# A change to a kernel

A Trainium2 kernel in raw Bass. Each change is traced through the code before it is run; then its result is given, and at the end why.

## The inputs

From the reference program:

~~~python
kernel_name = 'mk_cond_resid_d2_seqx_r2_36115d'
_drawn_inputs = setup_inputs
def setup_inputs(seed: int=0):
    np.random.seed(seed)
    _w = jnp.asarray
    def _rec_inputs():
        import jax
        import jax.numpy as jnp
        _rk = jax.random.key(seed)
        x = -7.109e-05 + 0.9999 * jax.random.normal(jax.random.fold_in(_rk, 1), (32, 128, 1024), jnp.float32)
        _lenS = 128 - jax.random.randint(jax.random.fold_in(_rk, 7), (32,), 0, max(1, 128 // 4) + 1, jnp.int32)
        _lenS2 = 128 - jax.random.randint(jax.random.fold_in(_rk, 8), (32,), 0, max(1, 128 // 4) + 1, jnp.int32)
        itok_B_1_198 = jax.random.randint(jax.random.fold_in(_rk, 11), (32,), 1, 199, jnp.int32)
        cond_1 = jax.random.uniform(jax.random.fold_in(_rk, 12), (32, 1), jnp.float32, 0.0, 1.37214)
        return (x, itok_B_1_198, cond_1)
    x, itok_B_1_198, cond_1 = _rec_inputs()
    def _L0_cond_setup():
        import jax, jax.numpy as jnp
        import numpy as np
        B, C, T = (128, 128, 1024)
        S, D = (200, 128)
        key = jax.random.key(seed)
        k1, k2, k3 = jax.random.split(key, 3)
        x = jax.random.normal(k1, (B, C, T), dtype=jnp.float32)
        conditions = jax.random.randint(k2, (B,), 0, S, dtype=jnp.int64)
        weights = jax.random.normal(k3, (S, C, D), dtype=jnp.float32) / jnp.sqrt(jnp.float32(C))
        return {'x': x, 'conditions': conditions, 'weights': weights}
    _L0_cond_all = _L0_cond_setup()
    _L0_cond_in = {k: v for k, v in _L0_cond_all.items() if k in ('weights',)}
    del _L0_cond_all
    def _L1_cond_setup():
        import jax, jax.numpy as jnp
        import numpy as np
        B, S, D_MODEL, NHEAD = (4, 1024, 1024, 16)
        HEAD_DIM = D_MODEL // NHEAD
        key = jax.random.key(seed)
        ks = jax.random.split(key, 6)
        scale = 1.0 / np.sqrt(D_MODEL)
        return {'hidden_states': jax.random.normal(ks[0], (B, S, D_MODEL), dtype=jnp.float32), 'attention_precision': jax.random.uniform(ks[1], (B, 1, 1), dtype=jnp.float32, minval=0.5, maxval=2.0), 'Wq': jax.random.normal(ks[2], (D_MODEL, D_MODEL), dtype=jnp.float32) * scale, 'Wk': jax.random.normal(ks[3], (D_MODEL, D_MODEL), dtype=jnp.float32) * scale, 'Wv': jax.random.normal(ks[4], (D_MODEL, D_MODEL), dtype=jnp.float32) * scale, 'Wo': jax.random.normal(ks[5], (D_MODEL, D_MODEL), dtype=jnp.float32) * scale}
    _L1_cond_all = _L1_cond_setup()
    _L1_cond_in = {k: v for k, v in _L1_cond_all.items() if k in ('Wq', 'Wk', 'Wv', 'Wo')}
    del _L1_cond_all
    return {'x': x, 'itok_B_1_198': itok_B_1_198, 'cond_1': cond_1, 'L0_cond_weights': _L0_cond_in['weights'], 'L1_cond_Wq': _L1_cond_in['Wq'], 'L1_cond_Wk': _L1_cond_in['Wk'], 'L1_cond_Wv': _L1_cond_in['Wv'], 'L1_cond_Wo': _L1_cond_in['Wo']}
def setup_inputs(seed=0):
    import zlib
    import numpy as np
    out = dict(_drawn_inputs(seed))
    spreads = {}
    factors = {}
    for name, (base, spread) in spreads.items():
        noise = np.random.default_rng([zlib.crc32(name.encode()), seed]).standard_normal(out[name].shape)
        drawn = base * np.exp(spread * noise) if base else spread * noise
        out[name] = jnp.asarray(drawn.astype(out[name].dtype))
    for name, factor in factors.items():
        out[name] = (out[name] * factor).astype(out[name].dtype)
    return out
~~~

## The kernel

This version passes the check below. Parts that the changes do not touch are left out, as marked.

~~~python
from contextlib import ExitStack
import numpy as np
import concourse.bass as bass
from concourse import mybir
B, S, D, H, HD = 32, 128, 1024, 16, 64
GB = 4
NG = B // GB
T = GB * S
DC = D // 128
NC = 4
NW = 200
NEG = -3.0e38
NGRP = 2 * NG
STEPS = 64
PAIR = 28
# ... lines 16 to 29 left out
    def put(self, t, item):
        self.due.setdefault(round(t * TICK), []).append(item)
    def __call__(self, tick):
        return self.due.get(tick, ())
def cond_attention(nc, x, idx, cond, w0, wq, wk, wv, wo, mask_d, ident_d, out):
    f32, f32r, i32 = mybir.dt.float32, mybir.dt.float32r, mybir.dt.int32
    ACT, ALU, AX = mybir.ActivationFunctionType, mybir.AluOpType, mybir.AxisListType.X
    pe, act, dve, pool, sp = nc.tensor, nc.scalar, nc.vector, nc.gpsimd, nc.sync
# ... lines 38 to 46 left out
    with ExitStack() as ctx:
        def sb(name, shape, dt=f32, where=ctx):
            return where.enter_context(nc.sbuf_tensor("t_" + name, shape, dt))
        def pb(name):
            return ctx.enter_context(nc.psum_tensor("p_" + name, [128, 512], f32))
        def sem(name):
            return ctx.enter_context(nc.semaphore(name))
        ident = sb("ident", [128, 128])
        mask = sb("mask", [128, 128])
        beta = sb("beta", [128, B])
# ... lines 57 to 59 left out
        XH = [sb("XH0", [128, DC, T], f32r)]
        XL = [sb("XL0", [128, DC, T], f32r)]
# ... lines 62 to 65 left out
        with ExitStack() as early:
            for n in range(3):
                slot(n, early)
            with nc.sbuf_tensor("t_W0a", [128, DC, 512], f32) as tile:
                W0 = [tile]
            slot(3, early)
# ... lines 72 to 75 left out
        with ExitStack() as early:
            slot(4, early)
            with nc.sbuf_tensor("t_W0b", [128, DC, 512], f32) as tile:
                W0.append(tile)
            slot(5, early)
        XH.append(sb("XH1", [128, DC, T], f32r))
        XL.append(sb("XL1", [128, DC, T], f32r))
        with ExitStack() as early:
            slot(6, early)
        with nc.sbuf_tensor("t_Y1", [128, DC, 256], f32) as tile:
            Y1 = tile
        with nc.sbuf_tensor("t_VV0", [128, GB, 8, 128], f32r) as tile:
            VV = [tile]
        VH = [sb("VH0", [128, GB, 512], f32r)]
        with nc.sbuf_tensor("t_R1", [128, 2, D], f32) as tile:
            R1 = tile
        VL = [sb("VL0", [128, GB, 512], f32r)]
        with ExitStack() as early:
            SH = sb("SH", [128, 4, 512], f32r, early)
            SL = sb("SL", [128, 4, 512], f32r, early)
        with ExitStack() as early:
            BH = sb("BH", [128, 4, 512], f32r, early)
            BL = sb("BL", [128, 4, 512], f32r, early)
# ... lines 99 to 102 left out
        with ExitStack() as early:
            XR = sb("XR", [128, DC, 256], f32, early)
            with nc.sbuf_tensor("t_TS1", [128, 4, 512], f32) as tile:
                TS = [None, tile]
            GA = sb("GA", [128, 3, 512], f32, early)
            SUM = sb("SUM", [128, 3, 512], f32, early)
            VR = sb("VR", [128, 4, 512], f32, early)
            with nc.sbuf_tensor("t_TS0", [128, 4, 512], f32) as tile:
                TS[0] = tile
            PR = [sb(f"PR{n}", [128, 512], f32, early) for n in range(2)]
            PRH = sb("PRH", [128, 512], f32r, early)
            TT = sb("TT", [128, 2, DC, 32], f32, early)
            XT = [sb(f"XT{n}", [128, D], f32, early) for n in range(3)]
            xh = [sb(f"xh{n}", [128, 512], f32r, early) for n in range(2)]
            xl = [sb(f"xl{n}", [128, 512], f32r, early) for n in range(2)]
            wr = [sb(f"wr{n}", [128, 128], f32, early) for n in range(4)]
            wh = sb("wh", [128, 128], f32r, early)
            wl = sb("wl", [128, 128], f32r, early)
# ... lines 121 to 127 left out
        WEL = sb("WEL", [128, 4, 512], f32r)
        PT = sb("PT", [128, GB, 256])
        xr = [sb(f"xr{n}", [128, D]) for n in range(2)]
# ... lines 131 to 140 stand in the diff
        PTL = sb("PTL", [128, GB, 256], f32r)
        AT = sb("AT", [128, 2, 2, 128])
        AC = sb("AC", [128, 2, 2, 128])
# ... lines 144 to 147 left out
        PJ = [pb(f"PJ{n}") for n in range(3)]
        SC = [pb("SC0"), pb("SC1")]
        PV2 = ctx.enter_context(nc.psum_tensor("p_PV", [128, 2, 512], f32))
        PV = [PV2[:, 0, :], PV2[:, 1, :]]
        LP = pb("LP")
        pe_q, pe_k, pe_v, pe_o = sem("q_block"), sem("k_block"), sem("v_block"), sem("o_block")
        pe_sc, pe_pv = sem("scores"), sem("values")
        pe_a, pe_b = sem("l0_product"), sem("l0_turned")
        act_w, dve_w = sem("w_high"), sem("w_low")
        act_q, dve_q = sem("q_high"), sem("q_low")
        act_k, dve_k = sem("k_high"), sem("k_low")
# ... lines 159 to 161 left out
        act_X, act_XR, dve_X, dve_XR = sem("x_high"), sem("x_raw"), sem("x_low"), sem("x_raw_rest")
# ... lines 163 to 165 left out
        pe_P, act_r, dve_g = sem("v_product"), sem("v_first_product"), sem("v_gathered")
        act_p, dve_p, s_p = sem("qk_high"), sem("qk_low"), sem("store_qk")
        l_p = [sem(f"load_qk{n}") for n in range(2)]
# ... lines 169 to 181 stand in the diff
        l_XH = [sem(f"load_xh{n}") for n in range(2)]
        l_XL = [sem(f"load_xl{n}") for n in range(2)]
        l_V = [sem(f"load_v{n}") for n in range(2)]
# ... lines 185 to 200 left out
        step_at, sc_at, pv_at = At(), At(), At()
        mask_at, exp_at, recip_at, norm_at, turn_at, move_at, half_at, ptl_at, other_at, own_at, at_at = (At() for _ in range(11))
# ... lines 203 to 207 left out
        order, bank_of, before = [], {}, {}
        def block(kind, item):
            bank_of[kind, item] = len(order) % 3
# ... lines 211 to 272 left out
        for p in range(2, NP):
            t = T_SEV + PAIR * (p - 2)
# ... lines 275 to 285 left out
        for p in range(2, NP):
            t = T_SEV + PAIR * (p - 2)
# ... lines 288 to 308 left out
        for m in range(16):
            t = T_SEV + PAIR * (2 + m // 2) + (10.5, 23.25)[m % 2]
# ... lines 311 to 317 left out
        for j in range(NGRP):
            t0 = T_ATT + STEPS * j
            for c in range(NC):
                n = 4 * j + c
                for i, kind in enumerate("qk"):
                    block(kind, n)
# ... lines 324 to 351 stand in the diff
                    other_at.put(v + 0.75, P)
                    own_at.put(own, P)
                    at_at.put(own + 1.25, P)
# ... lines 355 to 388 left out
                             (6, 26.5, 26.5), (4, 38.5, 38.5), (7, 46, 46)):
            O_fetch.put(T_END + high, (k, 0))
            O_fetch.put(T_END + low, (k, 1))
# ... lines 392 to 398 stand in the diff
                S_add.put(early + (1, 3, 7, 12)[i], (q, i))
            for i in range(7):
                A_high.put(early + (1, 2, 3, 5.5, 6.5, 10, 15)[i], (q, i))
                A_low.put(early + (2, 3, 4, 6.5, 7.5, 11, 16.5)[i], (q, i))
# ... lines 403 to 424 left out
        def x1_stores(z):
            return sum(x_slot(k) == z for k in range(B))
        XHP, XLP = ([t[:].rearrange("p d t -> p (d t)").rearrange("p (b d t) -> p b d t", b=2, d=DC) for t in ts] for ts in (XH, XL))
# ... lines 428 to 431 left out
        opening_banks = [LP, PV[1], SC[1], PV[0], SC[0]]
        def l0_bank(bb, h):
            return opening_banks[(2 * bb + h) % 5] if bb < GB else (LP, PV[1])[h]
# ... lines 435 to 476 left out
        def wait_x_free(engine, bb):
# ... lines 478 to 484 left out
            if turned_by_dve(bb - 2):
                engine.wait_ge(dve_X, 2 * (bb - 2) + 2)
# ... lines 487 to 489 left out
        def v_operand(p, i):
            if i in (0, 2, 5):
                k, b = {0: (0, 0), 2: (1, 0), 5: (1, 1)}[i]
                return tuple(x_place(t, 2 * p + b, slice(4 * k, 4 * k + 4)) for t in (XHP, XLP))
            s = S_ORDER[{1: 0, 3: 1, 4: 2, 6: 3}[i]]
            return four(SH[:, s, :]), four(SL[:, s, :])
        def v_bank(p, i):
            which = (0, 1, 0, 1, 2, 1, 2)[i]
            return (SC[0], SC[1], PV[0])[which] if p % 2 else PJ[which]
# ... lines 499 to 517 left out
        def operand(q, i):
            if q % 2:
                halves = XH[1][:, i, :], XL[1][:, i, :]
            elif i < 4:
                halves = VH[1][:, i, :], VL[1][:, i, :]
# ... lines 523 to 529 stand in the diff
        def p_tile(n):
            return PT if n % 2 == 0 else PT2 if n < 58 else xr[1][:].rearrange("p (i q) -> p i q", i=4)
        def v_high(tile, u):
            return tile[:, u].rearrange("p (a b) (c e) -> p a (b c) e", b=2, c=2)[:, :, 0:4:3, :]
# ... lines 534 to 549 left out
        def p_bank(q, i):
            which = (0, 1, 0, 1, 2, 1, 2)[i]
            return PJ[which] if q % 2 else (LP, SC[0], SC[1])[which]
        def y_half(q, k):
            if q % 2:
                return Y1[:, 4 * k:4 * k + 4, :].rearrange("p d (b s) -> p d b s", b=2)
            return (PP[:].rearrange("p u h k -> p (u h k)"), PT[:].rearrange("p u k -> p (u k)"))[k].rearrange("p (d b s) -> p d b s", d=4, b=2)
# ... lines 557 to 585 left out
            return sum(x_at_(k) == x_at_(j) for k in range(1, j + 1) if k != NG)
        def pe_wait_bank(kind, item):
            old = before[kind, item]
            if old is None:
# ... lines 590 to 596 stand in the diff
                pe.wait_ge(act_v, i + 1)
            else:
                pe.wait_ge(dve_out, i + 1)
        def three(bank, lh, ll, rh, rl, first, last, goes_on=False):
            pe.matmul(bank, lh, rh, start=first, stop=False, skip_group_check=goes_on)
            pe.matmul(bank, lh, rl, start=False, stop=False, skip_group_check=goes_on)
            return pe.matmul(bank, ll, rh, start=False, stop=last, skip_group_check=goes_on)
        def pe_plain_v(n, d):
# ... lines 605 to 609 left out
            if half == 0 and d % 4 == 0:
                pe.wait_ge(dve_X, 2 * b + d // 4 + 1)
            wh_, wl_ = wv_tile(8 * half + d)
            mm = three(PJ[bank_of["v", n]][:], x_place(XHP, b, d), x_place(XLP, b, d), wh_, wl_, d == 0, d == DC - 1)
            if d == DC - 1:
                mm.then_inc(pe_v, 1)
        def pe_step(kind, item, d):
# ... lines 617 to 642 left out
            mm = three(PJ[bank_of[kind, item]][:], lh, ll, x_chunk(XHP, z, d), x_chunk(XLP, z, d), d == 0, d == DC - 1)
            if d == DC - 1 and kind == "q":
                mm.then_inc(pe_q, 1)
            elif d == DC - 1:
                mm.then_inc(pe_k, 1)
        def pe_v_wait(p, i):
            k = p - 2
            if i in (0, 2, 5):
                pe.wait_ge(dve_X, 4 * p + {0: 1, 2: 2, 5: 4}[i])
# ... lines 652 to 666 left out
        def pe_v_step(p, i, d):
            if d == 0:
                pe_v_wait(p, i)
            lh, ll = v_operand(p, i)
# ... lines 671 to 686 stand in the diff
            P = U // 2
            if z == 0:
                pe.wait_ge(pool_pt, P + 1)
# ... lines 690 to 693 left out
            for h in range(2):
                moving = PS[:, 2 * u + h].rearrange("p a q -> p (a q)")
                mm = pe.matmul(PV2[:, z, 256 * h:256 * h + 256], VV[j % 2][:, u, 2 * c + h, :], moving, start=True, stop=True)
            mm.then_inc(pe_pv, 1)
        def pe_l0_a(bb, h):
            bank = l0_bank(bb, h)
            if bb < GB:
                pe.wait_ge(pool_wl, bb + 1)
                pe.wait_ge(dve_xl, 2 * bb + h + 1)
                if l0_bank_before(bb, h):
                    pe.wait_ge(dve_X, l0_bank_before(bb, h))
            else:
# ... lines 706 to 710 left out
                else:
                    pe.wait_ge(dve_X, l0_bank_before(bb, h))
                    if bb > GB and h == 1:
                        pe.wait_ge(dve_XR, raw_done(dve, bb - 1, 1))
            three(bank[:], wh[:], wl[:], xh[h][:], xl[h][:], True, True).then_inc(pe_a, 1)
        def pe_l0_b(bb, h):
            bank = l0_bank(bb, h)
            pe.wait_ge(act_x1, 2 * bb + h + 1)
            if bb == 0 and h == 0:
                pe.wait_ge(l_ident, 16)
            for k in range(4):
                tt = h * 4 + k
                mm = pe.transpose(bank[:, k * 128:(k + 1) * 128], x_tile(bb)[:, tt * 128:(tt + 1) * 128], ident[:])
            mm.then_inc(pe_b, 1)
        def pe_out_step(tick):
# ... lines 726 to 736 left out
            cols = slice(b * 128, (b + 1) * 128)
            rh, rl = wo_tile(quarter)
            mm = three(PJ[bank_of["o", o]][:], XH[1][:, row, cols], XL[1][:, row, cols], rh[:, d % 4, :], rl[:, d % 4, :], d == 0, d == DC - 1)
            if d == DC - 1:
                mm.then_inc(pe_o, 1)
        def pe_product(q, i):
# ... lines 743 to 757 left out
            for d in range(4):
                mm = three(bank[:], lh[:, d], ll[:, d], rh[:, d], rl[:, d], i in (0, 1, 4) and d == 0, d == 3, i in (2, 3, 5, 6))
            mm.then_inc(pe_R, 1)
        def pe_zeros(n):
            pe.wait_ge(pool_z, 1)
# ... lines 763 to 811 left out
        def act_x_high(bb, h):
# ... lines 813 to 822 left out
            act.activation(x_place(XHP, bb, slice(h * 4, h * 4 + 4)), raw_x(p, b, h), ACT.Copy).then_inc(act_X, 1)
        def act_sum_high(p, i):
# ... lines 825 to 830 left out
            act.activation(four(SH[:, s, :]), x_sum(s), ACT.Copy).then_inc(act_S, 1)
        def act_v_out(n):
# ... lines 833 to 841 left out
            act.activation(v_slot(n), bank[:], ACT.Copy).then_inc(act_v, 1)
# ... lines 843 to 845 left out
        def act_program():
            for tick in range(T_START * TICK, (T_OUT + 4) * TICK):
                for bb in l0_wh(tick):
# ... lines 849 to 851 left out
                    act.activation(wh[:], wr[bb % 4][:], ACT.Copy).then_inc(act_wh, 1)
                for bb, h in l0_xh(tick):
                    act_x_halves(bb, h)
                for bb, h in l0_x1(tick):
                    act.wait_ge(pe_a, 2 * bb + h + 1)
                    act.activation(x_tile(bb)[:, h * 512:(h + 1) * 512], l0_bank(bb, h)[:], ACT.Copy).then_inc(act_x1, 1)
                for p in r_at(tick):
# ... lines 859 to 864 left out
                    act.activation(GA[:, 0, :], v_bank(p, 0)[:], ACT.Copy).then_inc(act_r, 1)
                for bb, h in l0_X(tick):
                    act_X_half(bb, h)
                for bb, h in l0_move(tick):
# ... lines 869 to 871 left out
                    for i, j in moves(bb, h, act):
                        act.activation(move_to(bb, i, j), move_from(i, j), ACT.Copy).then_inc(act_XR, 1)
# ... lines 874 to 879 left out
                for j, u in v_split(tick):
# ... lines 881 to 885 left out
                    act.activation(v_high(VV[j % 2], u), by_heads(VX[:, u, :]), ACT.Copy).then_inc(act_vh, 1)
                for wi in w_high(tick):
                    act.wait_ge(l_wv[wv_load(wi)], 16 if wi < DC else 32)
                    act.activation(wv_tile(wi)[0], W0[wi // 8][:, wi % 8, :], ACT.Copy).then_inc(act_w, 1)
                for c, i in T_high(tick):
                    act.wait_ge(dve_T, 4 * c + i + 1)
                    act.wait_ge(dve_w, 16)
                    act.activation(WSH[T_SLOT[i]][:, c, :], raw_wv(c)[T_PLACE[i]], ACT.Copy).then_inc(act_T, 1)
                for m in p_split(tick):
# ... lines 895 to 898 left out
                    act.activation(high, raw, ACT.Copy).then_inc(act_p, 1)
                for n in kh_ev(tick):
                    act.wait_ge(pe_k, n + 1)
                    if n:
                        act.wait_ge(pe_sc, 4 * n)
                    else:
                        act.wait_ge(pool_z, 3)
# ... lines 906 to 912 stand in the diff
                        act.wait_ge(pe_sc, 4 * n)
# ... lines 914 to 920 stand in the diff
                    for h in range(2):
                        act.activation(PP[:, u, h, :], PP[:, u, h, :], ACT.Exp, bias=st[:, 0, u, h:h + 1],
                                       scale=1.0, accum_out=st[:, 1, u, h:h + 1]).then_inc(act_e, 1)
# ... lines 924 to 926 left out
                for P in half_at(tick):
                    n = P // 2
                    act.wait_ge(l_P, 160 * (n + 1))
                    if n:
                        act.wait_ge(pe_pv, 4 * n)
                    act.activation(p_half(P, 0), p_raw(P), ACT.Copy).then_inc(act_pt, 1)
                for P in other_at(tick):
# ... lines 934 to 937 left out
                    act.activation(AC[0:64, k], PV2[64:128, :, 0:128], ACT.Copy).then_inc(act_c, 1)
                    act.activation(AC[64:128, k], PV2[0:64, :, 256:384], ACT.Copy).then_inc(act_c, 1)
                for y in y_high(tick):
                    act.wait_ge(l_y, 16 * (y + 1))
                    act.wait_ge(pe_k, 4 * (NGRP - 1))
                    act.activation(XH[1][:, :, y * 128:(y + 1) * 128], y_piece(y), ACT.Copy).then_inc(act_Y, 1)
                for c, k in O_split(tick):
# ... lines 945 to 953 left out
                    act.activation(OH[:], wo_rows(O_PLACE[k]), ACT.Copy).then_inc(act_O, 1)
                for q, i in A_high(tick):
# ... lines 956 to 965 left out
                    act.activation(operand(q, i)[0], raw_operand(q, i), ACT.Copy).then_inc(act_A, 1)
                for q in f_at(tick):
# ... lines 968 to 973 left out
                    act.activation(LATE[:, 0, :], p_bank(q, 0)[:], ACT.Copy).then_inc(act_f, 1)
        def dve_turn(P):
            n, k = divmod(P, 2)
            dve.wait_ge(pool_n, P + 1)
            if n == 0:
# ... lines 979 to 984 stand in the diff
            dve.transpose(turned(n)[:, :, 4 * k:4 * k + 4, :], pp).then_inc(dve_t, 1)
        def dve_X_half(bb, h):
            p, b = divmod(bb, 2)
            k = p - 2
            chunks = slice(h * 4, h * 4 + 4)
# ... lines 990 to 994 left out
            dve.tensor_tensor(x_place(XLP, bb, chunks), bank, x_place(XHP, bb, chunks).bitcast(f32), ALU.subtract).then_inc(dve_X, 1)
# ... lines 996 to 1002 left out
        def dve_gather(p, i):
# ... lines 1004 to 1006 left out
            if i == 0:
# ... lines 1008 to 1010 left out
                dve.tensor_tensor(GA[:, 1, :], bank, GA[:, 0, :], ALU.add).then_inc(dve_g, 1)
            elif i == 1:
                dve.tensor_tensor(GA[:, 2, :], bank, GA[:, 0, :], ALU.add).then_inc(dve_g, 1)
            else:
# ... lines 1015 to 1018 left out
                dve.tensor_tensor(v_slot(n), bank, GA[:, (2, 0, 1)[i - 2], :], ALU.add).then_inc(dve_g, 1)
        def dve_program():
            dve.wait_ge(l_ix, 16)
            dve.tensor_scalar(ix2[:], ix[:], 0, NW, ALU.is_lt, ALU.mult).then_inc(dve_ix, 1)
            dve.wait_ge(dve_ix, 1)
            dve.tensor_tensor(ix[:], ix[:], ix2[:], ALU.add).then_inc(dve_ix, 1)
            dve.wait_ge(dve_ix, 2)
# ... lines 1026 to 1032 stand in the diff
                        continue
                    dve.wait_ge(act_xh, 2 * bb + h + 1)
                    dve.tensor_tensor(xl[h][:], x_tile(bb)[:, h * 512:(h + 1) * 512], xh[h][:].bitcast(f32), ALU.subtract).then_inc(dve_xl, 1)
                for p, i in g_at(tick):
# ... lines 1037 to 1054 left out
                for bb, h in x_low(tick):
                    p, b = divmod(bb, 2)
                    dve.wait_ge(act_X, 2 * bb + h + 1)
                    chunks = slice(h * 4, h * 4 + 4)
                    dve.tensor_tensor(x_place(XLP, bb, chunks), raw_x(p, b, h), x_place(XHP, bb, chunks).bitcast(f32), ALU.subtract).then_inc(dve_X, 1)
                for p, i in S_low(tick):
                    s = S_ORDER[i]
                    dve.wait_ge(act_S, 4 * (p - 2) + i + 1)
                    dve.tensor_tensor(four(SL[:, s, :]), x_sum(s), four(SH[:, s, :]).bitcast(f32), ALU.subtract).then_inc(dve_S, 1)
                for wi in w_low(tick):
                    high, low = wv_tile(wi)
                    dve.wait_ge(act_w, wi + 1)
                    dve.tensor_tensor(low, W0[wi // 8][:, wi % 8, :], high.bitcast(f32), ALU.subtract).then_inc(dve_w, 1)
                for c, i in T_add(tick):
# ... lines 1069 to 1074 left out
                    dve.tensor_tensor(raw[T_PLACE[i]], raw[left], raw[right], ALU.subtract).then_inc(dve_T, 1)
                for c, i in T_low(tick):
                    dve.wait_ge(act_T, 4 * c + i + 1)
                    high, low = WSH[T_SLOT[i]][:, c, :], WSL[T_SLOT[i]][:, c, :]
                    dve.tensor_tensor(low, raw_wv(c)[T_PLACE[i]], high.bitcast(f32), ALU.subtract).then_inc(dve_TL, 1)
                for m in p_split(tick - TICK):
                    raw, high, low = qk_piece(m)
                    dve.wait_ge(act_p, m + 1)
                    dve.tensor_tensor(low, raw, high.bitcast(f32), ALU.subtract).then_inc(dve_p, 1)
# ... lines 1084 to 1107 stand in the diff
                    dve.tensor_reduce(st[:, 0, u, :], PP[:, u], AX, ALU.max, negate=True).then_inc(dve_m, 1)
                for P in recip_at(tick):
                    u = 2 * (P % 2)
                    dve.wait_ge(act_e, 4 * P + 4)
                    dve.reciprocal(st[:, 2, u:u + 2, :], st[:, 1, u:u + 2, :]).then_inc(dve_r, 1)
                for P in turn_at(tick):
                    dve_turn(P)
                for P in own_at(tick):
                    k = P % 2
                    dve.wait_ge(act_c, 2 * P + 2)
                    if P >= 2 * (4 * NGRP - 1):
                        dve.wait_ge(pe_sc, GB * 64)
                    elif P >= 2:
                        dve.wait_ge(s_at[k], 16 * (P // 2))
                    for h in range(2):
                        r = slice(64 * h, 64 * h + 64)
                        both = PV2[r, :, 256 * h:256 * h + 256].rearrange("p u (a q) -> p u q a", a=2)
                        dve.tensor_reduce(at_tile(P)[r], both, AX, ALU.add).then_inc(dve_M, 1)
                for c, k in O_split(tick - TICK):
# ... lines 1127 to 1130 left out
                    dve.tensor_tensor(OL[:], wo_rows(O_PLACE[k]), OH[:].bitcast(f32), ALU.subtract).then_inc(dve_O, 1)
                for q, i in A_low(tick):
                    dve.wait_ge(act_A, 7 * q + i + 1)
                    ah, al = operand(q, i)
                    dve.tensor_tensor(al, raw_operand(q, i), ah.bitcast(f32), ALU.subtract).then_inc(dve_A, 1)
                for q, i in c_at(tick):
                    dve.wait_ge(pe_R, 7 * q + i + 2)
                    bank = p_bank(q, i + 1)[:]
                    if i == 0:
# ... lines 1140 to 1144 left out
                        dve.tensor_tensor(LATE[:, 1, :], bank, LATE[:, 0, :], ALU.add).then_inc(dve_c, 1)
                    elif i == 2:
                        if q == 0:
                            dve.wait_ge(s_out[2], 32)
                        dve.tensor_tensor(LATE[:, 2, :], bank, LATE[:, 0, :], ALU.add).then_inc(dve_c, 1)
                    else:
# ... lines 1151 to 1155 left out
                        dve.tensor_tensor(x1_half(q, b, half), bank, x1_half(q, b, half), ALU.add).then_inc(dve_c, 1)
                if T_END * TICK <= tick < T_PAIR * TICK and tick % (DC * TICK) == DC * TICK - 1:
# ... lines 1158 to 1160 left out
                    dve.tensor_tensor(out_tile(o), PJ[bank_of["o", o]][:], out_tile(o), ALU.add).then_inc(dve_out, 1)
        def pool_x_sum(p, i):
            k = p - 2
            a11, a12, a21, a22 = raw_x(p, 0, 0), raw_x(p, 0, 1), raw_x(p, 1, 0), raw_x(p, 1, 1)
            if i == 0:
# ... lines 1166 to 1170 left out
                pool.tensor_tensor(x_sum(0), a21, a22, ALU.add).then_inc(pool_Z, 1)
            elif i == 1:
                pool.wait_ge(pool_Z, 4 * k + 1)
                pool.tensor_tensor(x_sum(1), x_sum(0), a11, ALU.subtract).then_inc(pool_Z, 1)
            elif i == 2:
                pool.wait_ge(pool_Z, 4 * k + 2)
                if turned_by_dve(2 * p + 1):
                    pool.wait_ge(dve_X, 4 * p + 3)
                pool.tensor_tensor(x_sum(2), a11, a21, ALU.subtract).then_inc(pool_Z, 1)
            else:
                if k:
                    pool.wait_ge(dve_S, 4 * (k - 1) + 4)
                pool.tensor_tensor(x_sum(3), a12, x_sum(1), ALU.subtract).then_inc(pool_Z, 1)
        def pool_program():
            pool.memset(PRH[:].bitcast(f32), 0.0).then_inc(pool_z, 1)
            for tick in range(T_START * TICK, (T_OUT + 4) * TICK):
                if tick == (T_ATT - 20) * TICK:
                    pool.wait_ge(pe_b, products_turned(B, -1))
                    pool.wait_ge(dve_tt, half_turns(B, -1))
# ... lines 1190 to 1197 stand in the diff
                    pool.wait_ge(dve_g, 5 * (NP - 2))
                    pool.memset(PT2[:], 0.0).then_inc(pool_z, 1)
                if tick == (T_END - 76) * TICK:
                    pool.wait_ge(dve_O, 32)
                    pool.memset(xr[1][:], 0.0).then_inc(pool_z, 1)
                for bb in l0_wi(tick):
                    pool.wait_ge(l_w0[bb % 4], 16 * (bb // 4 + 1))
                    if bb == 0:
                        pool.wait_ge(l_ident, 16)
                    pool.tensor_tensor(wr[bb % 4][:], wr[bb % 4][:], ident[:], ALU.add).then_inc(pool_wi, 1)
                for bb in l0_wl(tick):
                    pool.wait_ge(act_wh, bb + 1)
                    pool.tensor_tensor(wl[:], wr[bb % 4][:], wh[:].bitcast(f32), ALU.subtract).then_inc(pool_wl, 1)
                for bb, h in l0_xl(tick):
# ... lines 1212 to 1214 left out
                    pool.tensor_tensor(xl[h][:], x_tile(bb)[:, h * 512:(h + 1) * 512], xh[h][:].bitcast(f32), ALU.subtract).then_inc(pool_xl, 1)
                for p, i in Z_add(tick):
                    pool_x_sum(p, i)
                for j, u in v_split(tick):
                    pool.wait_ge(act_vh, GB * j + u + 1)
                    pool.tensor_tensor(v_low(VV[j % 2], u), by_heads(VX[:, u, :]), v_high(VV[j % 2], u).bitcast(f32), ALU.subtract).then_inc(pool_vl, 1)
                for P in norm_at(tick):
                    u = 2 * (P % 2)
                    pool.wait_ge(dve_r, P + 1)
                    pp = PP[:, u:u + 2].rearrange("p u h k -> p (u h) k")
                    r = st[:, 2, u:u + 2, :].rearrange("p u h -> p (u h)").unsqueeze(2).to_broadcast([128, 4, 128])
                    pool.tensor_tensor(pp, pp, r, ALU.mult).then_inc(pool_n, 1)
                for P in ptl_at(tick):
                    pool.wait_ge(act_pt, P + 1)
                    pool.tensor_tensor(p_half(P, 1), p_raw(P), p_half(P, 0).bitcast(f32), ALU.subtract).then_inc(pool_pt, 1)
                for P in at_at(tick):
                    pool.wait_ge(dve_M, 2 * P + 2)
                    pool.tensor_tensor(at_tile(P), at_tile(P), AC[:, P % 2], ALU.add).then_inc(pool_at, 1)
                for y in y_low(tick):
                    cols = slice(y * 128, (y + 1) * 128)
                    pool.wait_ge(act_Y, y + 1)
                    pool.tensor_tensor(XL[1][:, :, cols], y_piece(y), XH[1][:, :, cols].bitcast(f32), ALU.subtract).then_inc(pool_Y, 1)
                for c, k in O_add(tick):
# ... lines 1238 to 1241 left out
                    pool.tensor_tensor(wo_rows(O_PLACE[k]), wo_rows(left), wo_rows(right), ALU.subtract).then_inc(pool_T, 1)
                for q, i in S_add(tick):
                    (a11, a21), (a12, a22) = ([y_half(q, k)[:, :, b, :] for b in range(2)] for k in range(2))
                    if i == 0:
# ... lines 1246 to 1248 left out
                        else:
                            pool.wait_ge(s_O, 32 * 32)
                            pool.wait_ge(l_P, 160 * 64)
                        pool.tensor_tensor(sums(0), a21, a22, ALU.add).then_inc(pool_S, 1)
                    elif i == 1:
                        pool.wait_ge(pool_S, 4 * q + 1)
                        pool.tensor_tensor(sums(1), sums(0), a11, ALU.subtract).then_inc(pool_S, 1)
                    elif i == 2:
                        pool.wait_ge(pool_S, 4 * q + 2)
                        pool.tensor_tensor(a21, a11, a21, ALU.subtract).then_inc(pool_S, 1)
                    else:
                        if q == 0:
                            pool.wait_ge(pool_at, 2 * 64)
                        pool.tensor_tensor(sums(3), a12, sums(1), ALU.subtract).then_inc(pool_S, 1)
                for q, i in x_at(tick):
# ... lines 1264 to 1269 left out
                    pool.tensor_tensor(x1_half(q, b, half), x1_half(q, b, half), LATE[:, i, :], ALU.add).then_inc(pool_x, 1)
# ... lines 1271 to 1353 left out
        def sp_load_X(j, i):
# ... lines 1355 to 1363 left out
            low, cols = i % 2, slice(1024 * (i // 2), 1024 * (i // 2) + 1024)
            to = (XH, XL)[low][z][:].bitcast(f32).rearrange("p d t -> p (d t)")[:, cols]
            sp.dma_start(to, (xth_d, xtl_d)[low][g][:, cols]).then_inc((l_XH, l_XL)[low][z], 16)
        def sp_load_V(j, k):
# ... lines 1368 to 1373 left out
            cols = slice(1024 * k, 1024 * k + 1024)
# ... lines 1375 to 1389 left out
        def sp_move_p(n):
# ... lines 1391 to 1395 left out
            if n == 59:
                sp.wait_ge(pool_z, 6)
            for i in range(4):
                for j in range(i + 1):
                    src = turned(n)[32 * i:32 * i + 32, j].rearrange("a u q -> a (u q)")
                    sp.dma_start(p_tile(n)[32 * j:32 * j + 32, i, :], src).then_inc(l_P, 16)
# ... lines 1402 to 1418 left out
        def sp_store_wo(c, k):
            m, cols = 8 * c + k, slice(c * 512, (c + 1) * 512)
            sp.wait_ge(act_O, m + 1)
            sp.dma_start(woh_d[k][:, cols], OH[:].bitcast(f32)).then_inc(s_O, 16)
            sp.wait_ge(dve_O, m + 1)
            sp.dma_start(wol_d[k][:, cols], OL[:].bitcast(f32)).then_inc(s_O, 16)
# ... lines 1425 to 1435 left out
        def sp_load_pair(q):
# ... lines 1437 to 1443 left out
            done = NG + 2 + q // 2
            sp_wait_at(done)
# ... lines 1446 to 1460 left out
        def sp_program():
            sp.dma_start(ix[:], idx).then_inc(l_ix, 16)
            sp_load_x(0)
            sp.dma_start(ident[:], ident_d).then_inc(l_ident, 16)
# ... lines 1465 to 1475 left out
            sp_load_x(3)
            sp_load_w0(3)
            for wi in range(8, 16):
# ... lines 1479 to 1486 stand in the diff
                    sp_load_w0(bb)
                for c in T_load(tick):
                    sp_load_sums(c)
# ... lines 1490 to 1509 left out
                for n in move_at(tick):
                    sp_move_p(n)
                for P in at_at(tick):
                    n, k = divmod(P, 2)
                    j, c = divmod(n, NC)
                    t0 = (j // NG * NC + c) * T + 256 * k
# ... lines 1516 to 1575 left out
~~~

## The check

Each version is built for the chip and then run in the instruction-level simulator with its race detector on. The run must end, and the outputs must be finite and agree with the reference within bounds. A version can fail by a data race, a semaphore race, a deadlock, NaN or inf, wrong values, a read of memory that it has not written, or a refusal by the build. The simulator fills memory that was never written with NaN and refuses most reads of bytes that still belong to an earlier tile.

## Change 1, to the kernel above

~~~diff
--- before.py
+++ after.py
@@ -131,10 +131,8 @@
         PP = sb("PP", [128, GB, 2, 128])
         with nc.sbuf_tensor("t_LATE", [128, 4, 512], f32) as tile:
             LATE = tile
-        KH = sb("KH", [128, GB, 256], f32r)
-        KL = sb("KL", [128, GB, 256], f32r)
-        QH = sb("QH", [128, T], f32r)
-        QL = sb("QL", [128, T], f32r)
+        KM = [sb(f"KM{h}", [128, GB, 256], f32r) for h in range(2)]
+        QM = [sb(f"QM{h}", [128, T], f32r) for h in range(2)]
         with nc.sbuf_tensor("t_PS", [128, 8, 2, 128], f32r) as tile:
             PS = tile
         PTH = sb("PTH", [128, GB, 256], f32r)
@@ -169,13 +167,14 @@
         l_W = [[sem(f"load_wq_wk{n}_{part}") for part in range(3)] for n in range(4)]
         l_W1 = sem("load_first_columns")
         act_Y, pool_Y = sem("y_high"), sem("y_low")
+        dve_l = sem("s_low_masked")
         dve_s, dve_m, act_e, dve_r = sem("masked"), sem("row_max"), sem("exp"), sem("row_recip")
         pool_n, dve_t = sem("normed"), sem("p_turned")
         act_pt, pool_pt, l_P = sem("pt_high"), sem("pt_low"), sem("load_pt")
         act_c, dve_M, pool_at = sem("at_other_rows"), sem("at_own_rows"), sem("at_out")
         dve_out = sem("out_row")
         dve_ix, dve_beta, pool_z = sem("index"), sem("beta"), sem("zeroed")
-        l_ix, l_ident, l_mask, l_cond = sem("load_ix"), sem("load_ident"), sem("load_mask"), sem("load_cond")
+        l_ix, l_ident, l_const = sem("load_ix"), sem("load_ident"), sem("load_mask_and_cond")
         l_x = [sem(f"load_x{n}") for n in range(4)]
         l_w0 = [sem(f"load_w0_{n}") for n in range(4)]
         l_wv = [sem(f"load_wv_chunk{n}") for n in range(12)]
@@ -324,28 +323,27 @@
                     for d in range(DC):
                         step_at.put(t0 + 16 * c + 8 * i + d, (kind, n, d))
                 done = t0 + 16 * c + 8
-                late = 2.5 if n else 0
+                late = 5 if n else 0
                 q_ev.put(done + late, n)
                 ql_ev.put(done + late + 1, n)
                 done += 8
                 kh_ev.put(done + 0.25, n)
                 kl_ev.put(done + 1, n)
-                a = done + 5
+                a = done + 7
                 for u in range(GB):
-                    k = u // 2
-                    sc_at.put(a + k, GB * n + u)
-                    mask_at.put(a + 1 + 2 * k, GB * n + u)
-                    exp_at.put(a + (2, 3, 4, 5)[u], GB * n + u)
-                move_at.put(a + 10, n)
+                    sc_at.put(a + (0, 0.5, 1, 3.5)[u], GB * n + u)
+                    mask_at.put(a + (1, 2, 3, 4.75)[u], GB * n + u)
+                    exp_at.put(a + (2.25, 3.25, 4.25, 6)[u], GB * n + u)
+                move_at.put(a + 10.25, n)
                 for k in range(2):
                     P = 2 * n + k
-                    recip_at.put(a + 4 + 2 * k, P)
-                    norm_at.put(a + 4.25 + 2 * k, P)
-                    turn_at.put(a + 7.5 + 1.5 * k, P)
+                    recip_at.put(a + (5, 7)[k], P)
+                    norm_at.put(a + (5.25, 7.25)[k], P)
+                    turn_at.put(a + (8, 9.75)[k], P)
                     last = n == 4 * NGRP - 1
-                    half_at.put(a + (20 if last else 25.25) + 0.5 * k, P)
-                    ptl_at.put(a + (20.75 if last else 26) + 1.5 * k, P)
-                    v = a + (27.25 + 3.25 * k if last else 29 + 4.5 * k)
+                    half_at.put(a + (22.5 if last else 25.25) + 0.5 * k, P)
+                    ptl_at.put(a + (23.25 if last else 26) + 1.5 * k, P)
+                    v = a + (29.25 + 3.25 * k if last else 29 + 4.5 * k)
                     own = v + (1.75 if n >= 4 * NGRP - 2 else (1.75, 8.5)[k])
                     for z in range(2):
                         pv_at.put(v, 2 * P + z)
@@ -392,7 +390,7 @@
         yp_load, xp_load, S_add, A_high, A_low, R_at, f_at, c_at, x_at, o_store = (At() for _ in range(10))
         for q in range(NPAIR):
             t = T_PAIR + PAIR * q
-            early = t - PAIR
+            early = t - PAIR + (5 if q == 0 else 0)
             yp_load.put(T_END + (24, 24.25)[q] if q < 2 else t - PAIR - 8, q)
             xp_load.put(t + 5 if q == 0 else t - PAIR + 8, q)
             for i in range(4):
@@ -523,7 +521,7 @@
             elif i < 6:
                 halves = tuple(t[:, 2 * (i - 4):2 * (i - 4) + 2, :].rearrange("p u s -> p (u s)") for t in (PTH, PTL))
             else:
-                halves = QH[:], QL[:]
+                halves = QM[0][:], QM[1][:]
             return tuple(four(h) for h in halves)
         def turned(n):
             return TB[:] if n < 58 else WR[:].rearrange("p a (b c) -> p (a b) c", b=2).rearrange("p j (u q) -> p j u q", u=8)
@@ -590,7 +588,7 @@
                 return
             kind, i = old
             if kind == "q":
-                pe.wait_ge(dve_q, i + 1)
+                pe.wait_ge(dve_q, 2 * i + 2)
             elif kind == "k":
                 pe.wait_ge(dve_k, 2 * i + 2)
             elif kind == "v":
@@ -671,16 +669,24 @@
             mm = three(v_bank(p, i)[:], lh[:, d], ll[:, d], WSH[i][:, d, :], WSL[i][:, d, :], i in (0, 1, 4) and d == 0, d == 3, i in (2, 3, 5, 6))
             if d == 3:
                 mm.then_inc(pe_P, 1)
+        def s_bank(U):
+            return (SC[0], SC[1], LP)[U % 3][:].rearrange("p (h l k) -> p h l k", h=2, l=2)
         def pe_scores(U):
             n, u = divmod(U, GB)
             cols = slice(u * 128, (u + 1) * 128)
             if u == 0:
                 pe.wait_ge(dve_k, 2 * n + 2)
+                pe.wait_ge(act_k, 4 * n + 4)
             if U == 0:
                 pe.wait_ge(act_v, 2 * GB + NP - 2)
                 pe.wait_ge(dve_g, 5 * (NP - 2))
-            z = u // 2
-            three(SC[z][:, 256 * (u % 2):256 * (u % 2) + 256], QH[:, cols], QL[:, cols], KH[:, u, :], KL[:, u, :], True, True).then_inc(pe_sc, 1)
+            if U == 2:
+                pe.wait_ge(dve_X, 2 * B)
+            if U >= 3:
+                pe.wait_ge(dve_s, U - 2)
+            for h in range(2):
+                mm = pe.matmul(s_bank(U)[:, h].rearrange("p l k -> p (l k)"), QM[h][:, cols], KM[h][:, u, :], start=True, stop=True)
+            mm.then_inc(pe_sc, 1)
         def pe_values(U):
             n, u, z = U // GB, U % GB, U % 2
             j, c = divmod(n, NC)
@@ -906,7 +912,9 @@
                     pj = PJ[bank_of["k", n]][:].rearrange("p (b s) -> p b s", b=GB)
                     for h in range(2):
                         r = slice(64 * h, 64 * h + 64)
-                        act.activation(KH[r, :, 128 * h:128 * h + 128], pj[r], ACT.Copy).then_inc(act_k, 1)
+                        other = slice(64 - 64 * h, 128 - 64 * h)
+                        act.activation(KM[h][r, :, 0:128], pj[r], ACT.Copy).then_inc(act_k, 1)
+                        act.activation(KM[h][other, :, 0:128], pj[r], ACT.Copy).then_inc(act_k, 1)
                 for n in q_ev(tick):
                     act.wait_ge(pe_q, n + 1)
                     if n:
@@ -914,7 +922,9 @@
                     else:
                         for z in range(3):
                             act.wait_ge(s_x1[z], 16 * x1_stores(z))
-                    act.activation(QH[:], PJ[bank_of["q", n]][:], ACT.Copy).then_inc(act_q, 1)
+                    for h in range(2):
+                        r = slice(64 * h, 64 * h + 64)
+                        act.activation(QM[h][r], PJ[bank_of["q", n]][r, :], ACT.Copy).then_inc(act_q, 1)
                 for U in exp_at(tick):
                     u = U % GB
                     act.wait_ge(dve_m, U + 1)
@@ -979,6 +989,7 @@
                 dve.wait_ge(dve_g, 5 * (NP - 2))
             elif n == 58:
                 dve.wait_ge(s_O, 32 * 32)
+                dve.wait_ge(l_P, 160 * n)
             elif k == 0:
                 dve.wait_ge(l_P, 160 * n)
             pp = PP[:, 2 * k:2 * k + 2].rearrange("p u h (j c) -> p j (u h) c", j=4)
@@ -1026,7 +1037,7 @@
             dve.tensor_scalar(ix2[:], ix[:], 0, NW - 1, ALU.max, ALU.min).then_inc(dve_ix, 1)
             for tick in range(T_START * TICK, (T_OUT + 4) * TICK):
                 if tick == 8 * TICK:
-                    dve.wait_ge(l_cond, 16)
+                    dve.wait_ge(l_const, 32)
                     dve.tensor_scalar(beta[:], beta[:], 4.0, HD ** -0.5, ALU.min, ALU.mult).then_inc(dve_beta, 1)
                 for bb, h in l0_xl(tick):
                     if bb >= GB:
@@ -1084,24 +1095,28 @@
                 for n in kl_ev(tick):
                     pj = PJ[bank_of["k", n]][:].rearrange("p (b s) -> p b s", b=GB)
                     for h in range(2):
-                        r, k = slice(64 * h, 64 * h + 64), slice(128 * h, 128 * h + 128)
-                        dve.wait_ge(act_k, 2 * n + h + 1)
-                        dve.tensor_tensor(KL[r, :, k], pj[r], KH[r, :, k].bitcast(f32), ALU.subtract).then_inc(dve_k, 1)
+                        r = slice(64 * h, 64 * h + 64)
+                        dve.wait_ge(act_k, 4 * n + 2 * h + 2)
+                        dve.tensor_tensor(KM[h][r, :, 128:256], pj[r], KM[h][r, :, 0:128].bitcast(f32), ALU.subtract).then_inc(dve_k, 1)
                 for n in ql_ev(tick):
-                    dve.wait_ge(act_q, n + 1)
-                    dve.tensor_tensor(QL[:], PJ[bank_of["q", n]][:], QH[:].bitcast(f32), ALU.subtract).then_inc(dve_q, 1)
+                    for h in range(2):
+                        r, other = slice(64 * h, 64 * h + 64), slice(64 - 64 * h, 128 - 64 * h)
+                        dve.wait_ge(act_q, 2 * n + h + 1)
+                        dve.tensor_tensor(QM[h][other], PJ[bank_of["q", n]][r, :], QM[h][r].bitcast(f32), ALU.subtract).then_inc(dve_q, 1)
                 for U in mask_at(tick):
                     n, u = divmod(U, GB)
                     bb = GROUP[n // NC] * GB + u
+                    dve.wait_ge(pe_sc, U + 1)
+                    if U == 0:
+                        dve.wait_ge(l_const, 32)
+                        dve.wait_ge(dve_beta, 1)
                     if n and u == 0:
                         dve.wait_ge(dve_t, 2 * n)
-                    dve.wait_ge(pe_sc, GB * n + 2 * (u // 2) + 2)
-                    if U == 0:
-                        dve.wait_ge(l_mask, 16)
-                        dve.wait_ge(dve_beta, 1)
-                    dve.scalar_tensor_tensor(
-                        out=PP[:, u], in0=SC[u // 2][:, 256 * (u % 2):256 * (u % 2) + 256].rearrange("p (h k) -> p h k", h=2), scalar=beta[:, bb:bb + 1],
-                        in1=mask[:].unsqueeze(1).to_broadcast([128, 2, 128]), op0=ALU.mult, op1=ALU.add).then_inc(dve_s, 1)
+                    dve.scalar_tensor_tensor(out=PP[:, u], in0=s_bank(U)[:, :, 1], scalar=beta[:, bb:bb + 1],
+                                             in1=mask[:].unsqueeze(1).to_broadcast([128, 2, 128]), op0=ALU.mult, op1=ALU.add).then_inc(dve_l, 1)
+                    dve.wait_ge(dve_l, U + 1)
+                    dve.scalar_tensor_tensor(out=PP[:, u], in0=s_bank(U)[:, :, 0], scalar=beta[:, bb:bb + 1],
+                                             in1=PP[:, u], op0=ALU.mult, op1=ALU.add).then_inc(dve_s, 1)
                 for U in mask_at(tick):
                     u = U % GB
                     dve.wait_ge(dve_s, U + 1)
@@ -1190,8 +1205,8 @@
                     pool.wait_ge(s_p, 32 * 16)
                     for z in range(3):
                         pool.wait_ge(s_x1[z], 16 * x1_stores(z))
-                    pool.memset(KH[:].bitcast(f32), 0.0).then_inc(pool_z, 1)
-                    pool.memset(KL[:].bitcast(f32), 0.0).then_inc(pool_z, 1)
+                    pool.memset(KM[0][:].bitcast(f32), 0.0).then_inc(pool_z, 1)
+                    pool.memset(KM[1][:].bitcast(f32), 0.0).then_inc(pool_z, 1)
                 if tick == (T_ATT - 8) * TICK:
                     pool.wait_ge(dve_S, 4 * (NP - 2))
                     pool.memset(PT[:], 0.0).then_inc(pool_z, 1)
@@ -1479,8 +1494,8 @@
                 sp_load_wv(wi)
             for tick in range(T_START * TICK, (T_OUT + 4) * TICK):
                 if tick == 0:
-                    sp.dma_start(mask[:], mask_d).then_inc(l_mask, 16)
-                    sp.dma_start(beta[:], cond.to_broadcast([128, B])).then_inc(l_cond, 16)
+                    sp.dma_start(mask[:], mask_d).then_inc(l_const, 16)
+                    sp.dma_start(beta[:], cond.to_broadcast([128, B])).then_inc(l_const, 16)
                 for bb in l0_load(tick):
                     sp_load_x(bb)
                 for bb in l0_w(tick):
~~~

### Trace

1. Hunks in order.
 - KH, KL, QH, QL become KM[0..1] and QM[0..1].
 - `l_mask`, `l_cond` merge into `l_const`; `dve_l` is new.
 - Attention ticks move (`late`, `a`, score, mask, exp, move, recip, norm, turn, last half/ptl/v).
 - `early` of q 0 moves by 5.
 - `operand(q, 6)` names QM.
 - The PE bank wait on `dve_q` becomes 2i+2.
 - `s_bank` rotates SC0, SC1, LP; `pe_scores` is two matmuls.
 - ACT makes four K copies and two Q copies; DVE makes two Q lows.
 - `dve_turn` at n 58 gains an `l_P` wait.
 - The mask becomes two DVE instructions.
 - Pool memsets, the constant loads and the beta wait follow the renames.

2. Space. KH, KL were 4 KiB per partition each, QH, QL 2 KiB each. KM is 2 x 4 KiB, QM 2 x 2 KiB, in the same order, so every address after them stays. The freed LATE (8 KiB) still lies exactly over the first two. Semaphores: minus two, plus two; the total stays.

3. Arithmetic. For h=0, r is 0:64 and other is 64:128. `KM[0][r, :, 0:128]` and `KM[0][other, :, 0:128]` both hold K high; columns 128:256 hold K low on r and the memset zero on other. `QM[0]` holds Q high on r and Q low on other. One matmul over 128 partitions gives columns 0:128 = QhKh + QlKh, columns 128:256 = QhKl + 0. These are the same three products as before. For h=1 the halves swap consistently. Nothing in the printed attention code writes the zero block before the last scores, so it survives for the scores of all 64 chunks.

4. Output shape. `s_bank(U)[:, h]` flattens l,k to 256 contiguous fp32, so h=0 takes bytes 0..1023 and h=1 1024..2047 of one 2 KiB bank. The h=1 `start=True` clears the bank's written bits; does that hurt h=0? The Trainium skill's PSUM page says bits are cleared and data is not, and h=0 never accumulates again. Closed.

5. K counts. ACT raises `act_k` four times per chunk. DVE waits 4n+2h+2: n=0 gives 2, 4; n=63 gives 254, 256. Each count covers both copies of that head. While ACT reads `pj[64:128]` for h=1, DVE reads `pj[0:64]`; the PSUM page lets different quadrants of one bank be accessed together. PE waits `act_k` 4n+4 and `dve_k` 2n+2.

6. Q counts. The printed Q copy hunk must increment for `dve.wait_ge(act_q, 2 * n + h + 1)` to be met. Quoted from the diff, the line is `act.activation(QM[h][r], PJ[bank_of["q", n]][r, :], ACT.Copy).then_inc(act_q, 1)`: two per chunk, 2n+1 and 2n+2. DVE raises `dve_q` twice, and the bank wait is 2i+2. Quadrants are again disjoint between ACT's h=1 and DVE's h=0. Does PE see Q low ready, with no `dve_q` wait in `pe_scores`? `ql_ev` at done+late+1 is 9 for n=0 and 14 afterwards; `kl_ev` is 17. So Q low precedes K low on DVE, whose queue the skill calls strict FIFO, and `dve_k` comes behind it.

7. Reuse of KM and QM. ACT waits `pe_sc` 4n before both K and Q of chunk n; U 4n-1 raises it to 4n, after both matmuls, as the increment is on the last and matmuls complete in program order. DVE follows ACT's counts. At n=0, K waits `pool_z` 3: PRH is 1, KM[0] 2, KM[1] 3. That count is unchanged. Q at n=0 waits all x1 stores of the three XT tiles. ACT now writes the former QL bytes, which DVE wrote before; could an older reader of them be unordered? The waits of this region (x1 stores) point to the XT tiles. Their PE transposes precede `pe_q` on PE. The exact offset depends on lines 121 to 127, left out; the printed lines show no open reader.

8. LP. Its opening role is l0 banks for h=0 up to bb=31. PE at U=2 waits `dve_X` 64, and at U=0 `dve_g` 5(NP-2), which follows the products fed by the moved raw X. Then rotation: U=3 waits `dve_s` 1 (mask of U=0, same bank), U=130 waits 128 (U=127), U=255 waits 253 (U=252). All match U-3. At the end, q=0 products write LP, last read by U=254. Their inputs are loaded into PP, so that load has to follow the last PP turns, hence the last masks; the waits of `sp_load_pair` are partly left out.

9. Mask. The first instruction reads PSUM low scores, beta and the mask into PP; `dve_l` U+1 is waited; the second reads PSUM high and PP in place. One PSUM tensor input each, legal. `dve_s` counts once per U, so the reduce and PE waits hold. Masked value -3e38 plus small scores stays finite. PP reuse: for u=0 `dve_t` 2n, turned on the same engine at a+9.75 before the next a+16.

10. Cycles. Take a as zero: scores 0, 0.5, 1, 3.5; masks 1, 2, 3, 4.75; exps 2.25 to 6; recips 5 and 7. Score u=3 needs mask u=0 at 1. Recip P0 needs exps at 2.25 and 3.25; recip P1 needs 6. The next q copy at a+6 needs score u=3 at 3.5 and its block, finished about a+1. The next `kh_ev` at 9.25 is later still. No loop.

11. The tail. Last a moves by 2 and v from +27.25 to +29.25, so the last `at_at` moves by 4 ticks. S_add(0,3) waits `pool_at` 128 on the same Pool queue; its `early` moves by 5, so the order kept before is kept. ACT's half at a+22.5 waits `pe_pv` 252, values of n=62 at this a+17.5. Whether a left-out `v_split` tick falls before a value step it needs cannot be seen.

12. Constants. Both loads add 16 to `l_const`, and both waits ask 32, the full sum; no partial value is used. The n=58 turn waits `l_P` 9280, the total of moves 0..57, issued long before.

13. Weighing: no printed line breaks. The riskiest new access is the score write into LP, closed by `pe.wait_ge(dve_s, U - 2)` and `pe.wait_ge(dve_X, 2 * B)`. Remaining doubt lies in shifted ticks against left-out ones, as a deadlock. The forecast is a pass.

Verdict before the run: it passes the check (chance of passing: 80 in 100).

### Result

The version passed the check. It also gave the right result on a Trainium2 chip.

## Why change 1 passed

A near version failed with a semaphore race:

~~~text
SemaphoreRace: SP (I-2416) increments semaphore 169:load_pt from 9280 to 9296 and is not ordered after Activation (I-12701)'s wait for it >= 9280, which can be met by SP (I-2392) (incremented it to 9136), SP (I-2393) (incremented it to 9152), SP (I-2394) (incremented it to 9168), SP (I-2395) (incremented it to 9184), SP (I-2396) (incremented it to 9200), SP (I-2397) (incremented it to 9216), SP (I-2398) (incremented it to 9232), SP (I-2399) (incremented it to 9248), SP (I-2400) (incremented it to 9264), SP (I-2401) (incremented it to 9280) and also by SP (I-2393) (incremented it to 9152), SP (I-2394) (incremented it to 9168), SP (I-2395) (incremented it to 9184), SP (I-2396) (incremented it  [cut]
~~~

From that version to this one:

~~~diff
--- before.py
+++ after.py
@@ -990,4 +990,5 @@
             elif n == 58:
                 dve.wait_ge(s_O, 32 * 32)
+                dve.wait_ge(l_P, 160 * n)
             elif k == 0:
                 dve.wait_ge(l_P, 160 * n)
~~~

The near version broke at the turn of chunk 58. `sp_move_p(n)` raises `l_P` by 16 for each of ten copies, 160 per chunk, and ACT's `act.wait_ge(l_P, 160 * (n + 1))` in `half_at` must be met by chunk n's copies alone. So chunk n+1's copies must be ordered after that wait or after the copies it counts.

In the near version the n = 58 branch waited only on `s_O`. The message shows ACT's wait for 9280 = 160 * 58, the half of chunk 57, and SP's next increment from 9280 to 9296, by count chunk 58's first copy. Nothing ordered that copy after the wait or after all the copies it counts, so later increments could have met it.

The added line `dve.wait_ge(l_P, 160 * n)` asks 9280 before DVE turns chunk 58. Chunk 58's copies carry what that turn wrote; the SP wait on it is in lines left out of `sp_move_p`. The other chunks above 0 already had this wait through `elif k == 0:`, which the 58 branch bypassed. The message's second set of increments leaves out SP (I-2392), and its end is cut. With the line, chunk 57's ten copies have all landed before that turn, so a copy of chunk 58 that follows the turn can no longer stand in for one of them in meeting ACT's 9280. The rule is that a later increment must be ordered after the wait or after the increments that the wait counted.

The trace in hindsight. The forecast was right, but the trace passed over the deciding place: step 12 closes the n = 58 wait with "issued long before", which answers deadlock only and never asks what the wait protects.

Step 11's numbers hold: `v` goes from a+27.25 to a+29.25 and `a` moves by 2, so the last `at_at` moves by 4, and `early` of q 0 moves by 5. Step 8 misstates LP's opening use: `opening_banks[(2 * bb + h) % 5]` gives LP to (bb, h) = (0, 0) and (2, 1) among the first four, and to every h = 0 only from bb = 4 on; the wait for `dve_X` 64 covers all of them.

Steps 7, 8 and 11 rested partly on left-out lines. The pass settles, for the simulator, the doubts over the Q bytes, LP's load and shifted ticks; the chip gave the right result too.

To carry over. When attention steps are retimed around a DMA semaphore shared by successive chunks, check in every special-cased branch, such as n = 58, that the next chunk's increments are ordered after each wait for the previous count or after the increments which that wait counts.
